# A change to a kernel

A Trainium2 kernel in raw Bass. Each change is traced through the code before it is run; then its result is given, and at the end why.

## The inputs

From the reference program:

~~~python
kernel_name = 'mk_seq_preln_d4_jaxref_r8_e7dad8'
~~~

The reference program's inputs, by name, type and shape:

~~~text
L0_attn_x: float32 [1, 2048, 128]
L0_attn_decay_logit: float32 [128]
L0_attn_W: float32 [128, 128]
L0_attn_b: float32 [128]
L0_attn_conv_w: float32 [128, 1, 5]
L0_attn_conv_b: float32 [128]
L0_ffn_gate_w: float32 [16, 128]
L0_ffn_w1: float32 [16, 128, 64]
L0_ffn_w3: float32 [16, 128, 64]
L0_ffn_w2: float32 [16, 64, 128]
L1_attn_W_qkv: float32 [128, 384]
L1_attn_ln_gamma: float32 [8]
L1_attn_ln_beta: float32 [8]
L1_attn_W_proj: float32 [128, 128]
L1_attn_b_proj: float32 [128]
L1_ffn_gate_w: float32 [16, 128]
L1_ffn_w_gate: float32 [16, 128, 64]
L1_ffn_w_up: float32 [16, 128, 64]
L1_ffn_w_down: float32 [16, 64, 128]
L1_ffn_ws_gate: float32 [128, 64]
L1_ffn_ws_up: float32 [128, 64]
L1_ffn_ws_down: float32 [64, 128]
L2_attn_W_qkva: float32 [384, 128]
L2_attn_gamma: float32 [128]
L2_ffn_Wg: float32 [128, 8]
L2_ffn_bg: float32 [8]
L2_ffn_W1: float32 [8, 128, 256]
L2_ffn_b1: float32 [8, 256]
L2_ffn_W2: float32 [8, 256, 128]
L2_ffn_b2: float32 [8, 128]
L3_attn_proj_mat: float32 [8, 128]
L3_attn_wq: float32 [128, 128]
L3_attn_bq: float32 [128]
L3_attn_wk: float32 [128, 128]
L3_attn_bk: float32 [128]
L3_attn_wv: float32 [128, 128]
L3_attn_bv: float32 [128]
L3_attn_wo: float32 [128, 128]
L3_attn_bo: float32 [128]
L3_attn_ln1_g: float32 [128]
L3_attn_ln1_b: float32 [128]
L3_attn_w1: float32 [128, 512]
L3_attn_b1: float32 [512]
L3_attn_w2: float32 [512, 128]
L3_attn_b2: float32 [128]
L3_attn_ln2_g: float32 [128]
L3_attn_ln2_b: float32 [128]
L3_ffn_W1: float32 [128, 512]
L3_ffn_b1: float32 [512]
L3_ffn_W2: float32 [512, 128]
L3_ffn_b2: float32 [128]
~~~

## The kernel

This version passes the check below. Parts that the changes do not touch are left out, as marked.

~~~python
from contextlib import ExitStack
import numpy as np
import concourse.bass as bass
from concourse import mybir
F32 = mybir.dt.float32
F32R = mybir.dt.float32r
U32 = mybir.dt.uint32
ALU = mybir.AluOpType
ACT = mybir.ActivationFunctionType
AX = mybir.AxisListType
P = 128
T = 2048
CH = 512
NC = T // CH
TL = CH // P
NH, HD = 16, 8
# ... lines 17 to 79 left out
PIECES = pieces()
READY_AT = {name: i + 1 for i, p in enumerate(PIECES) for name in p[2]}
class Ffn:
    def __init__(self, key, norm, tail, experts, blocks, up, gate, down, func, topk=0, spread=0,
                 spread_every=1, plain_block=None):
        self.key, self.norm, self.tail, self.experts, self.blocks = key, norm, tail, experts, blocks
# ... lines 86 to 94 left out
for _f in FFNS:
    _f.block0, _f.spread0, _f.router0 = _blk, _sp, _rt
    _blk += NC * _f.blocks
    _sp += NC * _f.spread
    _rt += NC * (1 if _f.experts else 0)
    _f.dense = not _f.experts
    _f.lag = 2 if _f.dense else 3
ROUTED = {f.norm: f for f in FFNS if f.experts}
LAST_NORM = 8
def build(nc, x_in, w_split, w_exact, w_raw, out):
    with ExitStack() as ctx:
# ... lines 106 to 173 left out
        def raw(name, a=0, n=None):
            o, w = RAW_AT[name]
            return WR[:, o + a:o + a + (w - a if n is None else n)]
# ... lines 177 to 217 left out
        hl_ready = sem("hl_ready")
# ... lines 219 to 229 left out
        masked = [sem("masked_dve"), sem("masked_pool")]
# ... lines 231 to 267 left out
        class Chain:
            def __init__(self, eng, s):
                self.eng, self.s, self.n = eng, s, 0
            def __call__(self, ins):
                self.n += 1
                ins.then_inc(self.s, 1)
                self.eng.wait_ge(self.s, self.n)
# ... lines 275 to 547 left out
        def yt_free(eng, t, c):
            if count(t, c):
                eng.wait_ge(yt_turned, count(t, c))
        def block_no(f, c, b):
            return f.block0 + f.blocks * c + b
# ... lines 553 to 555 left out
        def body_start(eng, t, c):
            if count(t, c):
                eng.wait_ge(yt_ready, count(t, c))
        def count_y(t, c):
            return {0: 0, 2: NC, 6: 2 * NC}[t] + c
        def ffn_steps(f):
            return [(c * f.blocks + b, c, b) for c in range(NC) for b in range(f.blocks)]
        def lagged(f, c, b, lag):
            k = c * f.blocks + b
            last = k == NC * f.blocks - 1
            return [divmod(i, f.blocks) for i in range(k - lag, k + (1 if last else -lag + 1)) if i >= 0]
        def in_stage(f, c, b, depth):
            return c * f.blocks + b >= depth
# ... lines 569 to 578 left out
        def hooks(f, c, b, hook, tail_late):
            if f is FFN0 and (c, b) == (0, 0):
                hook(12)
            for pos in STEPS_AT[f.blocks].get(b, ()):
                hook(pos)
            if b == (min(f.lag + tail_late, f.blocks - 1) if c else tail_late):
# ... lines 585 to 587 left out
        def ffn_pe(pe, f, c, hook):
# ... lines 589 to 598 left out
            def up(c, b):
                n = block_no(f, c, b)
# ... lines 601 to 608 left out
            def spread(c, b):
                if f.dense or b == f.plain_block or b % f.spread_every:
                    return
                n = block_no(f, c, b)
# ... lines 613 to 617 left out
                nc.tensor.matmul(SP[:, :], WE[0:2 * NH, o:o + P], SCT[0:2 * NH, bass.ds(c % 2 * CH, CH)],
                                 start=True, stop=True).then_inc(spread_full, 1)
            def down(c, b):
                n = block_no(f, c, b)
                if b == 0:
                    y_bank_free(pe, f.tail, c)
                    if f.experts == 8:
                        s = SCT[0:2 * NH, bass.ds(c % 2 * CH, CH)]
                        bh, bl = wh("b2_2")
                        nc.tensor.matmul(Y[:, :], bh[0:2 * NH, :], s, start=True, stop=False)
                        nc.tensor.matmul(Y[:, :], bl[0:2 * NH, :], s, start=False, stop=False)
                pe.wait_ge(hl_ready, n + 1)
                mm3(Y[:, :], wh(f.down, b * P), (rbuf[n % 2][:, :], rbuf[2 + n % 2][:, :]),
                    b == 0 and f.experts != 8, b == f.blocks - 1).then_inc(down_done, 1)
            for b in range(f.blocks):
                up(c, b)
                for at_ in lagged(f, c, b, 1 if f.gate else 0):
                    spread(*at_)
                for at_ in lagged(f, c, b, f.lag):
                    down(*at_)
                hooks(f, c, b, hook, 0)
        def ffn_act(a, chain, f, c, hook):
            if c == 0:
                body_start(a, f.tail, 0)
            def act(c, b):
                n = block_no(f, c, b)
                a.wait_ge(first_full, n + 1)
                if in_stage(f, c, b, 2):
                    a.wait_ge(hl_ready if f.dense else mul_done if f.gate else h_ready, n - 1)
                if f.gate:
                    nc.scalar.activation(AO[n % 2], G[n % 2][:, :], ACT.Silu).then_inc(act_done, 1)
                else:
                    bias = {"ffn2": "b1_2", "ffn3": "b1_3", "ffn4": "fb1"}[f.key]
                    nc.scalar.activation(AO[n % 2], G[n % 2][:, :], ACT.Relu, bias=raw(bias, b, 1))\
                        .then_inc(act_done, 1)
            def high(c, b):
                n = block_no(f, c, b)
                a.wait_ge(h_ready, n + 1)
                if in_stage(f, c, b, 2):
                    a.wait_ge(down_done, n - 1)
                nc.scalar.activation(rbuf[n % 2][:, :], HO[n % 3], ACT.Copy).then_inc(hh_ready, 1)
            def result(c):
                yt_free(a, f.tail, c)
                a.wait_ge(down_done, block_no(f, c, f.blocks - 1) + 1)
                bias = {"ffn3": raw("b2_3"), "ffn4": raw("fb2")}.get(f.key, zero)
                nc.scalar.activation(YT[:, :], Y[:, :], ACT.Identity, bias=bias).then_inc(yt_ready, 1)
            for b in range(f.blocks):
                act(c, b)
                if not f.dense:
                    for at_ in lagged(f, c, b, 2 if f.gate else 1):
                        high(*at_)
                if c and b == f.lag - 1:
                    result(c - 1)
                hooks(f, c, b, hook, 0)
            if c == NC - 1:
                result(c)
        def ffn_dve(v, chain, f, c, hook):
            if c == 0:
                body_start(v, f.tail, 0)
            def gate(c, b):
                n = block_no(f, c, b)
                v.wait_ge(act_done, n + 1)
                v.wait_ge(second_full, n + 1)
                if in_stage(f, c, b, 2):
                    v.wait_ge(h_ready, n - 1)
                nc.vector.tensor_tensor(MO[n % 2], AO[n % 2], U[n % 2][:, :], ALU.mult).then_inc(mul_done, 1)
            def weigh(c, b):
                n = block_no(f, c, b)
                v.wait_ge(mul_done if f.gate else act_done, n + 1)
                if in_stage(f, c, b, 3):
                    v.wait_ge(hl_ready, n - 2)
                src = MO[n % 2] if f.gate else AO[n % 2]
                if b == f.plain_block:
                    nc.vector.tensor_copy(HO[n % 3], src).then_inc(h_ready, 1)
                else:
                    v.wait_ge(spread_full, f.spread0 + f.spread * c + b // f.spread_every + 1)
                    nc.vector.tensor_tensor(HO[n % 3], src, SP[:, :], ALU.mult).then_inc(h_ready, 1)
            def split(c, b):
                n = block_no(f, c, b)
                v.wait_ge(act_done, n + 1)
# ... lines 698 to 704 stand in the diff
                    for at_ in lagged(f, c, b, 1):
                        weigh(*at_)
                elif f.dense:
# ... lines 708 to 722 stand in the diff
                    work()
        def stage0_pe(pe, c, hook):
            if c == 0:
                pe.wait_ge(made_ready, 1)
                pe.wait_ge(x32_ready, NC)
            pe.wait_ge(xl_ready, min(c + 2, NC))
            bank_, e = (Y, SP)[c % 2][:, :], c % 2
            if c >= 2:
                pe.wait_ge(yt_ready, c - 1)
            for k in range(TAPS):
                mm3(bank_, wh("taps", k * P), (chunk(XH, c, k), chunk(XL, c, k)), k == 0, False)
            pe.wait_ge(s_low, c + 1)
            mm3(bank_, wh("wt0s"), (rbuf[e][:, :], rbuf[2 + e][:, :]), False, True).then_inc(y_full, 1)
        def stage0_act(a, chain, c, hook):
            yt_free(a, 0, c)
            a.wait_ge(y_full, c + 1)
            nc.scalar.activation(YT[:, :], (Y, SP)[c % 2][:, :], ACT.Identity, bias=bias0).then_inc(yt_ready, 1)
        def stage0_dve(v, chain, c, hook):
            e = c % 2
            if hook and c < 2:
                return
            if c >= 2:
                v.wait_ge(y_full, c - 1)
            nc.vector.tensor_copy(rbuf[e][:, :], chunk(S0, c)).then_inc(s_high, 1)
            v.wait_ge(s_high, c + 1)
            nc.vector.tensor_tensor(rbuf[2 + e][:, :], chunk(S0, c), rbuf[e][:, :].bitcast(F32), ALU.subtract)\
                .then_inc(s_low, 1)
        UN = 2 * TL
        NU = NC * UN
        HU = NH // 2
        GR = 2 * NH
        QN = [S0[:, 0:CH], S0[:, CH:2 * CH]]
        KN = [S0[:, 2 * CH:3 * CH], S0[:, 3 * CH:4 * CH]]
        Zf = Z[:, :, :].rearrange("p a b -> p (a b)")
        AT = [Zf[:, 0:CH], Zf[:, CH:2 * CH]]
        qc, kc = Zf[:, 2 * CH:3 * CH], Zf[:, 3 * CH:4 * CH]
        KM = [B[:, 4 * k_:4 * k_ + 4, :].rearrange("p a b -> p (a b)").rearrange("p (h t) -> p h t", h=NH)
              for k_ in range(2)]
        PRB = [buf[8], buf[9]]
        PT = [buf[10], buf[11]]
        WK = sb("WK", [P, 3, CH])
        sqq, sqk = WK[:, 0, :], WK[:, 1, :]
        sdev, rstd = WK[0:GR, 2, :], WK[0:GR, 0, :]
        A32w = WK[:, 2, :]
        VTD = KVT[:, :, :, :].rearrange("p s j m -> p (s j m)").rearrange("p (w s t) -> p w s t", s=2, t=WIN)
        def VQ(c):
            return Y if c else R
        def attn_early_pe(pe, b):
# ... lines 771 to 789 stand in the diff
            if step == 0:
                pe.wait_ge(xl_ready, count(2, c) + 1)
                if c:
                    pe.wait_ge(v_placed, 2 * c)
                else:
                    pe.wait_ge(weights_sb, FFN0.router0 + NC)
                mm3(R[:, :], wh("wqk1c", 0), xs, True, True).then_inc(qkv_full, 1)
            if step == 1:
                pe.wait_ge(centred, 2 * c + 1)
                mm3(R[:, :], wh("wqk1c", P), xs, True, True).then_inc(qkv_full, 1)
            if step == 2:
                pe.wait_ge(centred, 2 * c + 2)
                nc.tensor.matmul(R[0:GR, :], raw("mean_k"), sqk, start=True, stop=False)
                nc.tensor.matmul(R[0:GR, :], raw("mean_q"), sqq, start=False, stop=True).then_inc(var_full, 1)
            if step == 3:
                if c:
                    y_bank_free(pe, 2, c - 1)
                else:
                    pe.wait_ge(var_read, 1)
                mm3(VQ(c)[:, :], wh("wv1"), xs, True, True).then_inc(qkv_full, 1)
            if step == 4:
                if not c:
                    pe.wait_ge(v_copied, 1)
                pe.wait_ge(rstd_qk, c + 1)
                nc.tensor.matmul(R[:, :], raw("spread_k")[0:GR, :], rstd, start=True, stop=True).then_inc(rstd_full, 1)
            if step == (4 if c else 5):
                if c:
                    pe.wait_ge(v_copied, c + 1)
                else:
                    pe.wait_ge(qk_read, 1)
                nc.tensor.matmul(VQ(c)[:, :], raw("spread_q")[0:GR, :], rstd, start=True, stop=True).then_inc(rstd_full, 1)
        def attn_values_pe(pe, c, half):
            pe.wait_ge(v_copied, c + 1)
            if half == 0:
                pe.wait_ge(qk_read, 2 * c + 2)
            else:
                pe.wait_ge(v_placed, 2 * c + 1)
            for w in range(4):
                i = nc.tensor.transpose(R[:, w * P:(w + 1) * P],
                                        VTD[:, 4 * half + w, :, :].rearrange("p s t -> p (s t)"), ident)
            i.then_inc(v_turned, 1)
        def attn_prepare_act(a, c, step):
            if step in (0, 1):
                src, sq, dst = ((R, sqq, qc), (R, sqk, kc))[step]
                a.wait_ge(qkv_full, 3 * c + 1 + step)
                if c and step == 0:
                    a.wait_ge(qk_ready, 2 * c)
                nc.scalar.activation(sq, src[:, :], ACT.Square)
                nc.scalar.activation(dst, src[:, :], ACT.Copy).then_inc(centred, 1)
            if step == 2:
                a.wait_ge(var_full, c + 1)
                if c >= 2:
                    a.wait_ge(al_ready, c - 1)
                nc.scalar.activation(sdev, R[0:GR, :], ACT.Sqrt, bias=epsv[0:GR, :]).then_inc(var_read, 1)
            if step == 3:
                a.wait_ge(qkv_full, 3 * c + 3)
                if c:
                    a.wait_ge(v_turned, 2 * c)
                for s_ in range(2):
                    i = nc.scalar.activation(VTD[:, :, s_, :], VQ(c)[:, :].rearrange("p (w t) -> p w t", t=WIN), ACT.Copy)
                i.then_inc(v_copied, 1)
        def attn_values_act(a, c, half):
            a.wait_ge(v_turned, 2 * c + half + 1)
            if c:
                a.wait_ge(o_full, UN * (c - 1) + 4 * half + 4)
            src = R[:, :].rearrange("p (i w q h d) -> p i w q h d", i=2, w=2, q=HU, h=2)
            for s_ in range(2):
                rows = slice(64 * s_, 64 * s_ + 64)
                for i_ in range(2):
                    for w in range(2):
                        i = nc.scalar.activation(VB[rows, 2 * half + i_, :, w, s_, 0:HD],
                                                 src[rows, i_, w, :, s_, :], ACT.Copy)
            i.then_inc(v_placed, 1)
        def attn_prepare_dve(v, c, step):
            if step == 2:
                v.wait_ge(var_read, c + 1)
                nc.vector.reciprocal(rstd, sdev).then_inc(rstd_qk, 1)
            if step == 4:
                for k, (bank_, x, dst) in enumerate(((R, kc, KN), (VQ(c), qc, QN))):
                    v.wait_ge(rstd_full, 2 * c + k + 1)
# ... lines 870 to 876 left out
        def attn_mask(e_, eng, tile, u, done):
            c, i_ = tile // TL, tile % TL
            if tile >= NC * TL:
                return
            eng.wait_ge(qk_ready, 2 * c + 1)
            if tile >= 2:
                eng.wait_ge(s_full, 2 * (tile - 2) + 1 + u)
            for h in range(HU * u, HU * u + HU):
                i = e_.tensor_scalar(KM[tile % 2][:, h, :], KN[c % 2][:, i_ * P:(i_ + 1) * P],
                                     raw("head_mask", h, 1), None, ALU.mult)
            i.then_inc(done, 1)
        def attn_pe(pe, c, hook):
            def scores(N):
# ... lines 890 to 893 left out
                pe.wait_ge(masked[u], tile + 1)
# ... lines 895 to 929 left out
            for n in range(UN):
                N = c * UN + n
                if n == 6 and nxt:
                    attn_prepare_pe(pe, c + 1, 4)
# ... lines 934 to 937 left out
                if n == 0:
                    attn_values_pe(pe, c, 1)
# ... lines 940 to 946 left out
                if n in (2, 3, 4, 5) and nxt:
                    attn_prepare_pe(pe, c + 1, n - 2)
                if n == 7 and nxt:
                    attn_values_pe(pe, c + 1, 0)
# ... lines 951 to 959 left out
        def attn_turn_pe(pe, c):
            pe.wait_ge(o_read, (c + 1) * TL)
            if c + 1 < NC:
                pe.wait_ge(qk_read, 2 * c + 4)
            for j in range(TL):
                i = nc.tensor.transpose(Y[:, j * P:(j + 1) * P], AT[c % 2][:, j * P:(j + 1) * P], ident)
            i.then_inc(a_turned, 1)
        def attn_project_pe(pe, c):
            pe.wait_ge(piece_ready, READY_AT["wproj"])
            pe.wait_ge(al_ready, c + 1)
            mm3(Y[:, :], wh("wproj"), (rbuf[0][:, :], rbuf[1][:, :]), True, True).then_inc(y_full, 1)
        def attn_out_act(a, c):
            a.wait_ge(a_turned, c + 1)
            if c:
                a.wait_ge(al_ready, c)
            nc.scalar.activation(A32w, Y[:, :], ACT.Copy).then_inc(a32_ready, 1)
        def attn_project_act(a, c):
            yt_free(a, 2, c)
            a.wait_ge(y_full, count_y(2, c) + 1)
            nc.scalar.activation(YT[:, :], Y[:, :], ACT.Identity, bias=raw("bproj")).then_inc(yt_ready, 1)
        def attn_project_dve(v, c):
            v.wait_ge(a32_ready, c + 1)
            if c:
                v.wait_ge(y_full, count_y(2, c))
            nc.vector.tensor_copy(rbuf[0][:, :], A32w).then_inc(ah_ready, 1)
            v.wait_ge(ah_ready, c + 1)
            nc.vector.tensor_tensor(rbuf[1][:, :], A32w, rbuf[0][:, :].bitcast(F32), ALU.subtract)\
                .then_inc(al_ready, 1)
        def attn_act(a, chain, c, hook):
            nxt = c + 1 < NC
            def probs(N):
                a.wait_ge(s_read, N + 1)
                nc.scalar.activation(PRB[N % 2], PRB[N % 2], ACT.Exp).then_inc(p_ready, 1)
            def evac(N):
                a.wait_ge(p_turned, N + 1)
                if N >= 2:
                    a.wait_ge(o_full, N - 1)
                nc.scalar.activation(PT[N % 2], U[N % 2][:, :], ACT.Copy).then_inc(pt_ready, 1)
            if c == 0:
                body_start(a, 2, 0)
            for n in range(UN):
                N = c * UN + n
                probs(N)
                if N:
                    evac(N - 1)
                if n == 1:
                    attn_values_act(a, c, 1)
                if n == 2 and c:
                    attn_out_act(a, c - 1)
                if n == 4 and c:
                    attn_project_act(a, c - 1)
                attn_hooks(n, c, hook, 4)
                if n in (2, 3, 4, 5) and nxt:
                    attn_prepare_act(a, c + 1, n - 2)
            if nxt:
                attn_values_act(a, c + 1, 0)
            else:
                evac(NU - 1)
                attn_out_act(a, c)
                attn_project_act(a, c)
        def attn_dve(v, chain, c, hook):
            nxt = c + 1 < NC
            def finish(tile):
                v.wait_ge(o_full, 2 * tile + 2)
                c_, i_ = tile // TL, tile % TL
                O = SP[:, 0:HU * 36].rearrange("p (q w h d) -> p q w h d", q=HU, w=2, h=2)
                for w in range(2):
                    rows = slice(64 * w, 64 * w + 64)
                    i = nc.vector.reciprocal(orec[rows, :].rearrange("p (q h) -> p q h", h=2),
                                             O[rows, :, w, :, HD])
                chain(i)
                for w in range(2):
                    rows = slice(64 * w, 64 * w + 64)
                    for h2 in range(2):
                        i = nc.vector.tensor_tensor(
                            AT[c_ % 2][rows, i_ * P:(i_ + 1) * P].rearrange("p (q h d) -> p q h d", h=2, d=HD)[:, :, h2, :],
                            O[rows, :, w, h2, 0:HD],
                            bcast(orec[rows, :].rearrange("p (q h) -> p q h", h=2)[:, :, h2].unsqueeze(2),
                                  [64, HU, HD]), ALU.mult)
                i.then_inc(o_read, 1)
# ... lines 1040 to 1045 stand in the diff
                v.wait_ge(s_full, N + 1)
                Sv = G[u][:, :].rearrange("p (h k) -> p h k", k=WIN)
                chain(nc.vector.tensor_reduce(amax[:, HU * u:HU * u + HU], Sv, AX.X, ALU.max))
                if N >= 2:
                    v.wait_ge(p_turned, N - 1)
                nc.vector.tensor_tensor(PRB[u].rearrange("p (h k) -> p h k", k=WIN), Sv,
                                        bcast(amax[:, HU * u:HU * u + HU].unsqueeze(2), [P, HU, WIN]), ALU.subtract)\
                    .then_inc(s_read, 1)
                if n == 6 and nxt:
                    attn_prepare_dve(v, c + 1, 4)
                if u == 0:
                    attn_mask(nc.vector, v, N // 2 + 1, 0, masked[0])
                elif N > 1:
                    finish(N // 2 - 1)
                if n == 0 and c == 0:
                    hook(-1)
                if n == 3 and c:
                    attn_project_dve(v, c - 1)
                attn_hooks(n, c, hook, 5)
                if n == 5 and nxt:
                    attn_prepare_dve(v, c + 1, 2)
            if not nxt:
                finish(NU // 2 - 1)
# ... lines 1069 to 1075 stand in the diff
                attn_hooks(n, c, hook, 4)
                work()
        SB = [(U[0], G[1], G[0]), (U[1], SP, Y)]
        def scan_start(eng, c):
            if c == 0:
                body_start(eng, 4, 0)
            elif c >= 2:
                eng.wait_ge(yt_ready, count(4, c - 1))
        def scan_pe(pe, c, hook):
            scan_start(pe, c)
            xs = (chunk(XH, c, PAD), chunk(XL, c, PAD))
            pe.wait_ge(piece_ready, READY_AT["wqkva"])
            pe.wait_ge(xl_ready, count(4, c) + 1)
            for k in range(3):
                mm3(SB[c % 2][k][:, :], wh("wqkva", (2 - k) * P), xs, True, True).then_inc(scan_in, 1)
        def scan_act(a, chain, c, hook):
            scan_start(a, c)
            a.wait_ge(scan_in, 3 * c + 1)
            nc.scalar.activation(buf[c % 2], SB[c % 2][0][:, :], ACT.Sigmoid).then_inc(sig_ready, 1)
        def scan_dve(v, chain, c, hook):
            scan_start(v, c)
            v.wait_ge(sig_ready, c + 1)
            v.wait_ge(scan_in, 3 * c + 2)
            chain(nc.vector.tensor_tensor_scan(buf[2], buf[c % 2], SB[c % 2][1][:, :], 0.0 if c == 0 else carry,
                                               ALU.mult, ALU.add))
            chain(nc.vector.tensor_copy(carry, buf[2][:, CH - 1:CH]))
            v.wait_ge(scan_in, 3 * c + 3)
            yt_free(v, 4, c)
            nc.vector.tensor_tensor(YT[:, :], buf[2], SB[c % 2][2][:, :], ALU.mult).then_inc(yt_ready, 1)
        UL = 16
        UALL = 2 * NC * UL
        TB = [G[0], G[1], U[0]]
        AHEAD = len(TB)
        def PB(cp):
            return U[1] if cp else R
        TURNED = [U[1], TN]
        KVB = [SP, R]
        OB = [SP, R]
        MB = [buf[0], buf[1]]
        RB = [buf[2], buf[3]]
        AB = [buf[4], buf[5]]
        SN = [buf[6], buf[7]]
        CS = [buf[8], buf[9]]
        P32 = [buf[10], buf[11]]
        FH, FL = wh("w1_2", 0, 4 * CH)
        V4 = STG[:, 0:2, :]
        A32 = VT3 = STG[:, 2, :]
        KS = [[t_[:, k:k + CH] for t_ in wh("keys_parts", 0, 2 * CH) for k in (0, CH)],
              [FH[:, k * CH:(k + 1) * CH] for k in range(4)]]
        TURN = 2.0 * float(np.pi)
        VSTEP = 4
        def proj_no(cp, s_):
            return min(cp, NC) * 5 + max(0, cp - NC) * 4 + s_
        def lin_proj_pe(pe, cp, s_):
            c = cp % NC
            xs = (chunk(XH, c, PAD), chunk(XL, c, PAD))
            k = proj_no(cp, s_)
            if s_ == 0:
                pe.wait_ge(xl_ready, count(6, c) + 1)
            if k:
                pe.wait_ge(proj_sb, k)
            else:
                pe.wait_ge(weights_sb, FFN2.router0 + NC)
            if cp and s_ == 0:
                pe.wait_ge(v4_ready, min(cp, NC))
            if s_ == VSTEP:
                mm3(PB(cp)[:, :], wh("wv3"), xs, True, True).then_inc(proj_full, 1)
            else:
                mm3(PB(cp)[:, :], wh("wk3" if cp < NC else "wq3", s_ * P), xs, True, True).then_inc(proj_full, 1)
        def lin_turn_pe(pe, cp):
            k = proj_no(cp, VSTEP)
            pe.wait_ge(proj_sb, k + 1)
            for j in range(TL):
                i = nc.tensor.transpose(PB(cp)[:, j * P:(j + 1) * P], VT3[:, j * P:(j + 1) * P], ident)
            i.then_inc(vt_turned, 1)
        def lin_turn_act(a, cp):
            k = proj_no(cp, VSTEP)
            a.wait_ge(vt_turned, cp + 1)
            if cp >= 2:
                a.wait_ge(unit_used, UL * (cp - 1))
# ... lines 1156 to 1168 left out
        def lin_split(e_, g, cp, s_):
# ... lines 1170 to 1180 left out
            e_.tensor_tensor(dst[lo, :], P32[s_ % 2][lo, :], dst[lo, :].bitcast(F32), ALU.subtract)\
# ... lines 1182 to 1358 left out
        def lin_dve(v, chain, cp, hook):
# ... lines 1360 to 1362 left out
            for n in range(UL):
# ... lines 1364 to 1367 left out
                if cp == NC and n == 1:
                    v.wait_ge(kv_turned, 1)
                    v.wait_ge(kvt_cleared, 1)
                    for s_ in range(2):
                        for j in range(4):
                            at_ = lambda ap2: ap2.rearrange("p (g k d) -> p g k d", g=4, d=HD)[:, :, j, :]
                            i = nc.vector.tensor_copy(at_(KVT[:, s_, j, :]), at_(TURNED[s_][:, j * P:(j + 1) * P]))
# ... lines 1375 to 1408 left out
        def slots():
# ... lines 1410 to 1412 left out
            for k, (body, t, n, c) in enumerate(bodies):
                tail = tails.pop() if tails else None
                if t is not None:
# ... lines 1416 to 1425 left out
        def walk(which, eng, chain, do_front, do_tail):
            late = False
            for body, c, tail, norm, route in slots():
                was_late, late = late, body == "stage0" or isinstance(body, Ffn) and body.dense
                late_norm = norm if not late else route if was_late else None
                def hook(pos):
# ... lines 1432 to 1434 left out
                    elif pos >= EARLY:
                        if body in (FFN0, FFN2):
                            early = (attn_early_pe, attn_early_act, attn_early_dve) if body is FFN0 else \
                                (lin_early_pe, lin_early_act, lin_early_dve)
                            early[which](eng, pos - EARLY)
# ... lines 1440 to 1447 left out
                if isinstance(body, Ffn):
                    (ffn_pe, ffn_act, ffn_dve)[which](*([eng] + ([chain] if which else []) + [body, c, hook]))
                else:
# ... lines 1451 to 1454 left out
                    BODY[body][which](*([eng] + ([chain] if which == 2 or which == 1 and body not in ("keys", "queries") else []) + args))
# ... lines 1456 to 1482 left out
        def _(g):
            chain = Chain(g, pool_chain)
            state = [0]
            def work(limit):
# ... lines 1487 to 1490 left out
                _, kind, _, at_, _, n = PIECES[i]
# ... lines 1492 to 1497 left out
                if kind == "exact":
                    nc.gpsimd.tensor_scalar(WE[:, at_:at_ + n], s_, 1.0, 0.0, ALU.mult, ALU.add)\
                        .then_inc(piece_ready, 1)
                else:
                    hi = WH[:, at_:at_ + n]
                    chain(nc.gpsimd.tensor_scalar(hi, s_, 1.0, 0.0, ALU.mult, ALU.add))
                    nc.gpsimd.tensor_tensor(WL[:, at_:at_ + n], s_, hi.bitcast(F32), ALU.subtract)\
# ... lines 1505 to 1538 left out
        def _(v):
# ... lines 1540 to 1562 left out
            def split_made(at_, n):
                o = SPLIT_AT["wt0s"][0] + at_
                chain(nc.vector.tensor_copy(WH[:, o:o + n], made[:, at_:at_ + n]))
                nc.vector.tensor_tensor(WL[:, o:o + n], made[:, at_:at_ + n], WH[:, o:o + n].bitcast(F32),
# ... lines 1567 to 1602 left out
def kernel(**inputs):
# ... lines 1604 to 1613 left out
    def blocks(a):
# ... lines 1615 to 1621 left out
    w = {
        "gate0": wide(f["L0_ffn_gate_w"].T), "w1_0": experts(f["L0_ffn_w1"]), "w3_0": experts(f["L0_ffn_w3"]),
        "w2_0": blocks(f["L0_ffn_w2"].reshape(-1, P)),
# ... lines 1625 to 1628 left out
        "wd1": blocks(np.concatenate([f["L1_ffn_w_down"].reshape(-1, P), f["L1_ffn_ws_down"], z64.T], axis=0)),
        "wqkva": f["L2_attn_W_qkva"].T, "gate2": wide(f["L2_ffn_Wg"]), "w1_2": experts(f["L2_ffn_W1"]),
        "w2_2": blocks(f["L2_ffn_W2"].reshape(-1, P)),
        "b2_2": rows(np.tile(np.stack([f["L2_ffn_b2"], np.zeros_like(f["L2_ffn_b2"])], axis=1).reshape(NH, P), (2, 1))),
        "wq3": four_times(f["L3_attn_wq"]), "wk3": four_times(f["L3_attn_wk"]), "wv3": f["L3_attn_wv"], "wo3": f["L3_attn_wo"],
        "w1_3": f["L3_attn_w1"], "w2_3": blocks(f["L3_attn_w2"]), "fw1": f["L3_ffn_W1"], "fw2": blocks(f["L3_ffn_W2"]),
# ... lines 1635 to 1648 left out
    for at_, name in ((0, "q"), (NH, "k")):
        w["mean_" + name] = (k[:, None] // HD + at_ == k[None, :2 * NH]).astype(np.float32) / HD
        w["spread_" + name] = rows((k[:2 * NH, None] == k[None, :] // HD + at_).astype(np.float32))
# ... lines 1652 to 1674 left out
~~~

## The check

Each version is built for the chip and then run in the instruction-level simulator with its race detector on. The run must end, and the outputs must be finite and agree with the reference within bounds. A version can fail by a data race, a semaphore race, a deadlock, NaN or inf, wrong values, a read of memory that it has not written, or a refusal by the build. The simulator fills memory that was never written with NaN and refuses most reads of bytes that still belong to an earlier tile. The race detector takes semaphore waits and drains, with what follows from them, as order. Queue order serves between TensorE's matmuls and transposes, except in the row-tile case below; on another engine it does not order a compute instruction's write after an earlier compute instruction's read, whatever the distance. It also counts as data races, when nothing orders them, two engines on one PSUM bank and 32-partition quadrant, reads included; two matmuls from different row tiles of one tiling mode into one bank and quadrant; and two Pool instructions in which different Q7 cores both read or both write the same 16 partitions, the cores being counted from each operand's start partition. A wait on an engine's compute instruction covers its earlier compute instructions. Most reads of SBUF or PSUM bytes last written under another tensor's name are refused, padding included.

## Change 1, to the kernel above

~~~diff
--- before.py
+++ after.py
@@ -698,7 +698,8 @@
                 if in_stage(f, c, b, 2):
                     v.wait_ge(down_done, n - 1)
                 nc.vector.tensor_copy(rbuf[n % 2][:, :], AO[n % 2]).then_inc(hh_ready, 1)
-                low(nc.vector, v, f, n)
+                if not low_on_pool(f, c, b):
+                    low(nc.vector, v, f, n)
             for b in range(f.blocks):
                 if f.gate:
                     gate(c, b)
@@ -708,15 +709,20 @@
                     split(c, b)
                 else:
                     weigh(c, b)
+                if not f.dense and (c, b) == (NC - 1, f.blocks - 1):
+                    for k in (2, 1):
+                        low(nc.vector, v, f, block_no(f, c, f.blocks - k))
                 hooks(f, c, b, hook, 1)
         def low(e_, eng, f, n):
             eng.wait_ge(hh_ready, n + 1)
             e_.tensor_tensor(rbuf[2 + n % 2][:, :], AO[n % 2] if f.dense else HO[n % 3],
                              rbuf[n % 2][:, :].bitcast(F32), ALU.subtract).then_inc(hl_ready, 1)
+        def low_on_pool(f, c, b):
+            return c * f.blocks + b < NC * f.blocks - 2
         def ffn_pool(g, chain, f, c, hook, work):
             for b in range(f.blocks):
-                if not f.dense:
-                    for at_ in lagged(f, c, b, 2):
+                for at_ in lagged(f, c, b, 0 if f.dense else 2):
+                    if low_on_pool(f, *at_):
                         low(nc.gpsimd, g, f, block_no(f, *at_))
                 hooks(f, c, b, hook, 0)
                 if b % 3 == 2:
@@ -771,19 +777,20 @@
             if b == 0:
                 pe.wait_ge(made_ready, 2)
                 pe.wait_ge(piece_ready, READY_AT["wv1"])
-            if b < 6:
-                attn_prepare_pe(pe, 0, b)
-            if b == 6:
-                attn_values_pe(pe, 0, 0)
+            if b != 4:
+                if b < 7:
+                    attn_prepare_pe(pe, 0, b if b < 4 else b - 1)
+                else:
+                    attn_values_pe(pe, 0, 0)
         def attn_early_act(a, b):
             if b < 4:
                 attn_prepare_act(a, 0, b)
-            if b == 6:
+            if b == 7:
                 attn_values_act(a, 0, 0)
         def attn_early_dve(v, b):
             if b == 3:
                 attn_prepare_dve(v, 0, 2)
-            if b == 5:
+            if b == 6:
                 attn_prepare_dve(v, 0, 4)
         def attn_prepare_pe(pe, c, step):
             xs = (chunk(XH, c, PAD), chunk(XL, c, PAD))
@@ -1040,6 +1047,7 @@
             if c == 0:
                 body_start(v, 2, 0)
                 attn_mask(nc.vector, v, 0, 0, masked[0])
+                attn_mask(nc.vector, v, 0, 1, masked[1])
             for n in range(UN):
                 N = c * UN + n
                 u = n % 2
@@ -1069,7 +1077,7 @@
                 attn_project_dve(v, c)
         def attn_pool(g, chain, c, hook, work):
             if c == 0:
-                attn_mask(nc.gpsimd, g, 0, 1, masked[1])
+                g.wait_ge(masked[1], 1)
             for n in range(UN):
                 if n % 2 == 0:
                     attn_mask(nc.gpsimd, g, c * TL + n // 2 + 1, 1, masked[1])
~~~

### Trace

1. Hunks in order.
- `split`: the dense `low` stays on the Vector engine only when `low_on_pool` is false. It touches `rbuf`, `AO`, `hh_ready`, `hl_ready`.
- `ffn_dve`: after the last routed block, `low` for the last two blocks runs on the Vector engine (`HO`, `rbuf`, `hl_ready`).
- `low_on_pool` is true below `NC * f.blocks - 2`. `ffn_pool` now loops with lag 0 for dense and 2 for routed.
- `attn_early_pe`: steps 4, 5 and values move to positions 5, 6 and 7; in `attn_early_act` values move to 7, in `attn_early_dve` step 4 to 6 (bank R, which VQ(0) is too).
- `attn_dve`: adds the mask of tile 0, half 1 (`KM[0]`, `masked[1]`). `attn_pool` waits for it instead of writing it.

2. Count of `low` calls. Let K = NC*blocks, with indices local to one FFN. For dense, `lagged(f, c, b, 0)` at an ordinary k gives `range(k, k+1)`, and at the last k also `range(k, k+1)`: one block per trip. Pool does 0..K-3. `split` does K-2 and K-1. For routed, lag 2 gives k-2 on ordinary trips, so k = K-2 gives K-4, and the last trip gives K-3, K-2, K-1, of which the guard keeps K-3. The Vector loop with `k in (2, 1)` gives K-2 and K-1. Every block gets exactly one increment, so no count is lost.

3. Routed FFN: can the Vector increment for K-2 precede Pool's for K-3? `weigh(K-1)` executes `v.wait_ge(hl_ready, n - 2)`, locally K-2, which needs increments 0..K-3, all from Pool. The Vector lows come after that wait, so the handover is ordered. The middle trip n = 5 waits for 3, lows 0..2, which frees `HO[2]`. The suspicion closes on that line.

4. Routed FFN: can the two Vector lows block? Low K-2 needs `hh_ready` K-1, low K-1 needs K. `high(K-1)` needs `h_ready` K, whose `weigh` is already issued, and `down_done` K-2, that is down(K-3). That needs `hl_ready` K-2, already reached by Pool. No circle there. The write of `rbuf[2 + n % 2]` is covered because `high(n)` waited `down_done` n-1, the down of block n-2.

5. Legality: Pool's dense `low` reads `AO[n % 2]` and `rbuf`, and writes `rbuf`. `AO` is declared in omitted lines. Pool cannot touch PSUM, as the Trainium skill's PSUM page states. `AO` is also the output of `nc.scalar.activation(AO[n % 2], G[n % 2][:, :], ...)`, with G as the PSUM source, and its declaration does not appear, so its memory cannot be confirmed from the printed lines.

6. Dense FFN, ordinary trips, say n = 4. ACT writes `AO[0]` after `a.wait_ge(hl_ready, n - 1)` = 3, which means lows 0..2, all Pool. The Vector engine waits `act_done` 5 and `down_done` 3, copies to `rbuf[0]`, and raises `hh_ready` to 5. Pool waits 5, writes `rbuf[2]`, and raises `hl_ready` to 5. Reuse of `rbuf[0]` is covered: `down_done` 3 means down(2), and down(2) waited `hl_ready` 3, so Pool's low(2) has read `rbuf[0]`. With only Pool incrementing in this part, the counts identify their lows.

7. Dense FFN, the handover. Take blocks K-3 (Pool) and K-2 (Vector). What must hold before the Vector low of K-2?
- `act(K-2)` waited `hl_ready` K-3: lows 0..K-4.
- `split(K-2)` waits `act_done` K-1 and `down_done` K-3: downs 0..K-4, hence lows 0..K-4.
- `low` waits `hh_ready` K-1, from the Vector copy just before it.
None includes Pool's low(K-3). For K = 16, Pool's low(13) needs only `hh_ready` 14, while the Vector low(14) needs `hh_ready` 15, and both increment `hl_ready` from 13.

8. Does a wait see the difference? `down(13)` on the PE has `pe.wait_ge(hl_ready, n + 1)` = 14. The value 14 is reached by Pool's low(13) or by the Vector's low(14), whichever ends first. So the PE can read `rbuf[3]` before Pool has written it. `act(15)` likewise has `a.wait_ge(hl_ready, 14)`, which protects `AO[1]`, still read by Pool's low(13). The old dense path had both lows on the Vector engine in queue order, so the wait named one producer. The routed rescue of step 3, the `hl_ready` wait in `weigh`, has no counterpart in `split`.

9. Could the `hooks` call between `split(K-3)` and `split(K-2)` order it? Its bodies are largely left out. In the printed lines nothing waits on Pool's low(K-3) from the Vector engine there, so the unordered pair stands on what is printed.

10. Between FFNs: Pool's first low waits on `hh_ready` for its block. For a dense next FFN that comes from a later Vector copy; for a routed one from `high`, behind `h_ready` of a later Vector instruction. A wait on an engine's compute instruction covers its earlier compute instructions, so the former Vector lows are in order. This handover closes.

11. Attention masks: Vector writes `KM[0]` half 1 and increments `masked[1]` to 1. Pool waits with `g.wait_ge(masked[1], 1)` before its tile 1 increment. The PE wait `masked[u]` at `tile + 1` keeps one producer per value. This pair is properly ordered, in contrast with step 7.

12. Early preparation: PE positions 0..3 run steps 0..3, position 5 step 4, 6 step 5, 7 values. ACT values move to 7 and Vector step 4 to 6. Step 4 on PE waits `rstd_qk` 1 from Vector position 3; Vector step 4 needs `rstd_full` 1 and 2, from PE positions 5 and 6. Values wait `qk_read` 2. The order is consistent. Whether a position 7 is ever called depends on lines that are left out.

13. Weighing: the masks, routed handover and counts close. The dense handover leaves two engines incrementing `hl_ready` unordered, with `down(K-3)` waiting on a value either can supply. Data hazards on `rbuf` and `AO` are consequences of that ambiguous wait. The forecast is a semaphore race at the end of the first dense FFN; the residual doubt is the omitted hooks.

Verdict before the run: it fails with a semaphore race (chance of passing: 13 in 100).

### Result

The version failed with a semaphore race.

~~~text
SemaphoreRace: DVE (I-4084) increments semaphore 146:hl_ready from 30 to 31 and is not ordered after PE (I-7971)'s wait for it >= 30, which can be met by Pool (I-300) (incremented it to 30) and also by this update: on hardware the wait may pass after either.
~~~

## Trying a fix

The message is about `hl_ready` 30 to 31 on DVE. `low` for block n raises it to n + 1, so Pool's increment to 30 is block 29 and DVE's is block 30. These are K-3 and K-2 of a first FFN with K = 32, likely the routed FFN0. The PE's wait for 30 is that of `down` for block 29.

Step 3 miscounts: in `weigh` for block 31, `n - 2` is 29, or K-3, which covers lows 0 to 28 only. The change's `for k in (2, 1)` loop therefore puts DVE's low 30 after neither Pool's low 29 nor the PE's wait.

DVE must await Pool's last count before its first low. `split` has the same gap, as step 7 found, and gets the same wait.

~~~diff
--- before.py
+++ after.py
@@ -700,4 +700,5 @@
                 nc.vector.tensor_copy(rbuf[n % 2][:, :], AO[n % 2]).then_inc(hh_ready, 1)
                 if not low_on_pool(f, c, b):
+                    v.wait_ge(hl_ready, n)
                     low(nc.vector, v, f, n)
             for b in range(f.blocks):
@@ -711,4 +712,5 @@
                     weigh(c, b)
                 if not f.dense and (c, b) == (NC - 1, f.blocks - 1):
+                    v.wait_ge(hl_ready, block_no(f, c, f.blocks - 2))
                     for k in (2, 1):
                         low(nc.vector, v, f, block_no(f, c, f.blocks - k))
~~~

The routed wait asks for exactly 30 in the message's case, which only Pool's lows can supply; the increment to 31 then follows the counted one. The dense wait does the same for K-2, and for K-1 it names the Vector engine's own low. Neither closes a circle in the printed code: Pool's low K-3 needs only work issued earlier on the Vector engine. The left-out hooks, and whether early position 7 is called, remain the risk. Chance of passing: 82 in 100.

The patched version passed the check.

The run confirms that order at the handover was missing and that nothing further fails; the patched version was not run on a chip. The patch cures the fault. It gives up the overlap of Vector's first low with Pool's last one. The dense wait was not tested alone. "needs only work issued earlier on the Vector engine" is too narrow: a routed low also needs ACT's `high` and the PE's `down_done`.

## Why change 1 failed

An increment that a wait did not count is safe when ordered after that wait, or after the increments it counted; the message reports neither order. Before the change one engine made all lows of an FFN: Pool the routed, Vector the dense.

A chip could compute wrong values: the Trainium skill's architecture page has engines synchronise only through semaphores. If Vector finished first, the PE could read `rbuf[3]` before Pool's write.

The trace in hindsight. The mechanism was right, and the dense handover has the fault too, but step 7 decided the forecast on that one alone, while step 3 closed the routed one that the message likely names.

Step 3 is false: "locally K-2, which needs increments 0..K-3". Its own middle trip, n = 5 waiting for 3, shows the right count.

Step 4's "already reached by Pool" and step 13's closing of the routed handover fall with it, and so does step 8's "routed rescue of step 3": the wait in `weigh` stops one low short of the handover.

Step 7's K = 16 was only an example for a dense FFN; the message gives only `f.block0` + K = 32 for the FFN it reports, and K = 32 itself assumes a first FFN, since the list of FFNs is left out. The message does not give the dense count. Steps 5, 9 and 12 rested on left-out lines. The first result shows that no hook orders the reported pair. The dense fault of step 7 was not reported; the wait added in `split` covers it in the patched version.

To carry over. When increments of one semaphore are divided between two engines, substitute the block's number into the waits before the second engine's first increment, and check that at least one of them, directly or through another engine, puts that increment after the first engine's last one or after the wait that counts it.
